# A change to a kernel

A Trainium2 kernel in Tile for eight cores. Each change is traced through the code before it is run; then its result is given, and at the end why.

## The inputs

From the reference program:

~~~python
kernel_name = 'mk_adj_resnorm_d2_adj_r2_402dfb'
_drawn_inputs = setup_float32
def setup_float32(seed: int=0):
    np.random.seed(seed)
    _w = jnp.asarray
    def _rec_inputs():
        import jax
        import jax.numpy as jnp
        _gk = jax.random.key(0)
        x = -0.0005207 + 1.001 * jax.random.normal(jax.random.fold_in(_gk, 1), (8192, 128), jnp.float32)
        _a = jax.random.bernoulli(jax.random.fold_in(_gk, 2), 0.000976562, (8192, 8192))
        _a = jnp.logical_or(_a, jnp.swapaxes(_a, -1, -2))
        _a = jnp.logical_or(_a, jnp.eye(8192, dtype=bool))
        _af = _a.astype(jnp.float32)
        _af = _af * jax.random.uniform(jax.random.fold_in(_gk, 3), (8192, 8192), jnp.float32, 0.05, 1)
        adj = _af
        return (x, adj)
    x, adj = _rec_inputs()
    def _L0_gnn_setup():
        import jax, jax.numpy as jnp
        import numpy as np
        N = 8192
        F_IN = 128
        F_OUT = 128
        key = jax.random.key(0)
        k1, k2, k3, k4 = jax.random.split(key, 4)
        x = jax.random.normal(k1, (N, F_IN), dtype=jnp.float32)
        adj = jax.random.uniform(k2, (N, N), dtype=jnp.float32)
        bound = 1.0 / np.sqrt(2 * F_IN)
        W = jax.random.uniform(k3, (F_OUT, 2 * F_IN), minval=-bound, maxval=bound, dtype=jnp.float32)
        b = jax.random.uniform(k4, (F_OUT,), minval=-bound, maxval=bound, dtype=jnp.float32)
        return {'x': x, 'adj': adj, 'W': W, 'b': b}
    _L0_gnn_all = _L0_gnn_setup()
    _L0_gnn_in = {k: v for k, v in _L0_gnn_all.items() if k in ('W', 'b')}
    del _L0_gnn_all
    def _L1_gnn_setup():
        import jax, jax.numpy as jnp
        import numpy as np
        N = 4096
        IN_DIM = 128
        OUT_DIM = 128
        EDGE_P = 0.002
        key = jax.random.key(0)
        k1, k2, k3, k4 = jax.random.split(key, 4)
        H = jax.random.normal(k1, (N, IN_DIM), dtype=jnp.float32)
        A = (jax.random.uniform(k2, (N, N)) < EDGE_P).astype(jnp.float32)
        limit = np.sqrt(6.0 / (IN_DIM + OUT_DIM)).astype(np.float32)
        W = jax.random.uniform(k3, (OUT_DIM, IN_DIM), minval=-limit, maxval=limit, dtype=jnp.float32)
        bound = 1.0 / np.sqrt(IN_DIM)
        b = jax.random.uniform(k4, (OUT_DIM,), minval=-bound, maxval=bound, dtype=jnp.float32)
        return {'H': H, 'A': A, 'W': W, 'b': b}
    _L1_gnn_all = _L1_gnn_setup()
    _L1_gnn_in = {k: v for k, v in _L1_gnn_all.items() if k in ('W', 'b')}
    del _L1_gnn_all
    return {'x': x, 'adj': adj, 'L0_gnn_W': _L0_gnn_in['W'], 'L0_gnn_b': _L0_gnn_in['b'], 'L1_gnn_W': _L1_gnn_in['W'], 'L1_gnn_b': _L1_gnn_in['b']}
def setup_float32(seed=0):
    import zlib
    import numpy as np
    out = dict(_drawn_inputs(seed))
    spreads = {}
    factors = {}
    for name, (base, spread) in spreads.items():
        noise = np.random.default_rng([zlib.crc32(name.encode()), seed]).standard_normal(out[name].shape)
        drawn = base * np.exp(spread * noise) if base else spread * noise
        out[name] = jnp.asarray(drawn.astype(out[name].dtype))
    for name, factor in factors.items():
        out[name] = (out[name] * factor).astype(out[name].dtype)
    return out
def setup_inputs():
    return {k: jnp.asarray(v).astype(jnp.bfloat16) for k, v in setup_float32(0).items()}
~~~

## The kernel

This version passes the check below.

~~~python
import concourse.bass as bass
from concourse import mybir
from concourse.libnrt import (
    PhysicalAddress,
    get_dma_mask_from_physical,
    logical_to_physical_core_id,
)
from concourse.masks import make_identity
BF = mybir.dt.bfloat16
F32 = mybir.dt.float32
U32 = mybir.dt.uint32
ACTF = mybir.ActivationFunctionType
ALU = mybir.AluOpType
NCH = 8
GROUPS = [list(range(8))]
def input_shard_spec():
    return {"adj": (("core_a", "core_b", "hbm"), None)}
def kernel(tc, ins, outs):
    nc = tc.nc
    x, adj, out = ins["x"], ins["adj"], outs[0]
    W0, b0 = ins["L0_gnn_W"], ins["L0_gnn_b"]
    W1, b1 = ins["L1_gnn_W"], ins["L1_gnn_b"]
    out_v = out[:, :].rearrange("(p k s) f -> k p (s f)", p=128, k=8)
    from contextlib import ExitStack
    with ExitStack() as st:
        big = st.enter_context(tc.sbuf_pool(name="big", bufs=1))
        wk = st.enter_context(tc.sbuf_pool(name="wk", bufs=2))
        hp = st.enter_context(tc.sbuf_pool(name="hp", bufs=2))
        ps_l0 = st.enter_context(tc.psum_pool(name="psl0", bufs=2))
        ps_l1 = st.enter_context(tc.psum_pool(name="psl1", bufs=4))
        ps_e = st.enter_context(tc.psum_pool(name="pse", bufs=2))
        adjT = [big.tile([128, 32, 128], U32, name=f"adjT{k}") for k in range(NCH)]
        xc = big.tile([128, 64 * 130], BF, name="xc")
        land = big.tile([128, 8192], BF, name="land")
        xT = big.tile([128, 8, 128], BF, name="xT")
        x1 = big.tile([128, 8, 128], BF, name="x1")
        hwn = big.tile([128, 8, 128], BF, name="hwn")
        ident = big.tile([128, 128], BF, name="ident")
        wsT = big.tile([128, 128], BF, name="wsT")
        wnT = big.tile([128, 128], BF, name="wnT")
        w1T = big.tile([128, 128], BF, name="w1T")
        ones = big.tile([1, 128], BF, name="ones")
        brow = big.tile([1, 258], BF, name="brow")
        dinv = big.tile([128, 8], F32, name="dinv")
        epsc = big.tile([128, 1], F32, name="epsc")
        def scratch(k, lo, n):
            return adjT[k][:, :, :].rearrange("p a b -> p (a b)").bitcast(BF)[:, lo:lo + n]
        wn = scratch(3, 1024, 256)
        w1n = scratch(3, 1280, 128)
        wz = scratch(2, 0, 512)
        xs = [scratch(4, 512 * j, 512) for j in range(16)]
        xcv = xc[:, :].rearrange("p (s f) -> p s f", f=130)
        oall = xT
        ogd = nc.dram_tensor("ogd", [8192, 128], BF)
        ogd_v = ogd[:, :].rearrange("(p k s) f -> k p (s f)", p=128, k=8)
        gath = ogd[:, :].rearrange("(r p k s) f -> k r p (s f)", r=8, p=16, k=8)
        xall = x[:, :].rearrange("(p s) f -> p s f", p=128)
        xv = scratch(5, 0, 8192).rearrange("p (s f) -> p s f", f=128)
        adjf = adj[:, :].rearrange("(p k b g) c -> k g b p c", p=16, k=8, b=2, g=4)[0]
        adjv = adj[:, :].rearrange("(p k b g) c -> k b p g c", p=16, k=8, b=2, g=4)
        ring = [big.tile([128, 8192], BF, name=f"raw{j}")[:, :] for j in range(2)]
        ring += [scratch(7, 0, 8192), scratch(6, 0, 8192)]
        raws = {}
        def loadx(h):
            nc.sync.dma_start(out=xv[:, 16 * h:16 * h + 16, :], in_=xall[:, 16 * h:16 * h + 16, :])
        def load(k):
            raw = raws[k] = ring[(0, 1, 2, 3, 0, 1, 2, 0)[k]]
            raw3 = raw.rearrange("p (g c) -> p g c", g=4)
            if k == 0:
                for g in range(4):
                    for q in range(4):
                        eng = nc.gpsimd if q == 3 else nc.sync
                        eng.dma_start(out=raw[32 * q:32 * q + 32, 2048 * g:2048 * g + 2048],
                                      in_=adjf[g][:, :, 2048 * q:2048 * (q + 1)])
                return
            for h in range(2):
                for q in range(4):
                    for b in range(2):
                        nc.sync.dma_start(
                            out=raw3[32 * q + 16 * b:32 * q + 16 * b + 16, 2 * h:2 * h + 2, :],
                            in_=adjv[k, b][:, 2 * h:2 * h + 2, 2048 * q:2048 * (q + 1)])
        def tr(k, g):
            src = raws[k][:, 2048 * g:2048 * g + 2048].bitcast(U32).rearrange("p (a c) -> p c a", c=32)
            dst = adjT[k][:, :, :].rearrange(
                "p c (i b g) -> p g c b i", i=16, b=2, g=4)[:, g]
            nc.vector.transpose(out=dst, in_=src)
        def lhs(k, s):
            return adjT[k][:, s // 2, :].bitcast(BF).rearrange(
                "p (i e) -> p e i", e=2)[:, s % 2, :]
        def yT(j):
            pt = ps_l1.tile([128, 512], BF, name="yt", tag="l1")
            for i in range(4):
                nc.tensor.transpose(pt[:, 128 * i:128 * i + 128], xv[:, 4 * j + i, :], ident[:, :])
            nc.vector.tensor_copy(xs[j], pt[:, :])
        def yM(j):
            py = ps_l1.tile([128, 512], F32, name="yp", tag="l1")
            for i in range(4):
                nc.tensor.matmul(py[:, 128 * i:128 * i + 128], lhsT=xs[j][:, 128 * i:128 * i + 128],
                                 rhs=wnT[:, :], start=True, stop=True)
            dst = xcv[:, 4 * j:4 * j + 4, 0:128]
            src = py[:, :].rearrange("p (s f) -> p s f", f=128)
            nc.scalar.copy(dst, src)
        def ysteps(lo, hi):
            for j in range(lo, hi + 2):
                if j < hi:
                    yT(j)
                if lo <= j - 2 < hi:
                    yM(j - 2)
        z0 = {}
        def l0(k, lo, hi):
            if lo == 0:
                z0[k] = ps_l0.tile([128, 129], F32, name="l0acc")
                nc.tensor.matmul(z0[k][:, :], lhsT=ones[:, :], rhs=brow[:, 0:129], start=True, stop=False)
            for s in range(lo, hi):
                nc.tensor.matmul(z0[k][:, :], lhsT=lhs(k, s), rhs=xcv[:, s, 0:129],
                                 start=False, stop=False)
            if hi == 64:
                nc.tensor.matmul(z0[k][:, 0:128], lhsT=xT[:, k, :], rhs=wsT[:, :], start=False, stop=True)
        e1v = {}
        def e1a(k):
            stats = wk.tile([128, 6], F32, name="stats")
            mv = wk.tile([128, 2], F32, name="mv")
            dm = wk.tile([128, 1], F32, name="dm")
            sd = wk.tile([128, 2], F32, name="sd2")
            nc.vector.bn_stats(stats[:, :], z0[k][:, 0:128])
            nc.vector.tensor_scalar(dm[:, :], z0[k][:, 128:129], 1e-34, None, op0=ALU.max)
            nc.vector.bn_aggr(mv[:, :], stats[:, :])
            nc.scalar.activation(sd[:, 1:2], dm[:, :], ACTF.Sqrt)
            nc.scalar.activation(sd[:, 0:1], mv[:, 1:2], ACTF.Sqrt, bias=epsc[:, :])
            e1v[k] = (mv, sd)
        def e1b(k):
            mv, sd = e1v[k]
            rs = wk.tile([128, 2], F32, name="rs2")
            nc.vector.reciprocal(rs[:, :], sd[:, :])
            nc.vector.tensor_scalar(x1[:, k, :], z0[k][:, 0:128], mv[:, 0:1], rs[:, 0:1],
                                    op0=ALU.subtract, op1=ALU.mult)
            nc.vector.scalar_tensor_tensor(dinv[:, k:k + 1], z0[k][:, 128:129], 0.0, rs[:, 1:2],
                                           op0=ALU.is_gt, op1=ALU.mult)
        x1Ts = {}
        def e2(k):
            pt = ps_e.tile([128, 128], BF, name="pe_t", tag="pse")
            nc.tensor.transpose(pt[:, :], x1[:, k, :], ident[:, :])
            x1T = x1Ts[k] = wk.tile([128, 128], BF, name="x1T")
            nc.scalar.copy(x1T[:, :], pt[:, :])
        def e3(k):
            h = ps_e.tile([128, 128], F32, name="pe_h", tag="pse")
            nc.tensor.matmul(h[:, :], lhsT=ones[:, :], rhs=brow[:, 129:257], start=True, stop=False)
            nc.tensor.matmul(h[:, :], lhsT=x1Ts[k][:, :], rhs=w1T[:, :], start=False, stop=True)
            nc.scalar.activation(hwn[:, k, :], h[:, :], ACTF.Copy, scale=dinv[:, k:k + 1])
            hb = hp.tile([16, 1024], BF, name="hb", tag="hb")
            nc.gpsimd.dma_start(out=hb[:, :], in_=hwn[:, k, :])
            inc = c2.remote_dma_broadcast_einops(
                land[:, 1024 * k:1024 * (k + 1)], hb[:, :], remote_sem=c2.sems[k],
                repeat="R p f -> S (R p) f")
            c2.wait_inc(c2.sems[k], inc, acquire=[land[:, 1024 * k:1024 * (k + 1)]])
        bank = {}
        home = [0, 1, 2, 3, 0, 1, 6, 7]
        def acc(a):
            return bank[home[a]][:, 256 * (a in (4, 5)):256 * (a in (4, 5)) + 128]
        def l1(a, b, last):
            first = home[a] not in bank
            if a in (6, 7) and first:
                bank[a] = ps_l0.tile([128, 128], F32, name="l1late", tag="l0acc")
            elif first:
                bank[a] = ps_l1.tile([128, 512], F32, name="l1acc", tag="l1")
            if last:
                nc.tensor.matmul(acc(a), lhsT=ident[:, :], rhs=hwn[:, a, :],
                                 start=False, stop=False)
            for s in range(8):
                nc.tensor.matmul(acc(a), lhsT=lhs(a, 8 * b + s),
                                 rhs=land[:, 1024 * b + 128 * s:1024 * b + 128 * (s + 1)],
                                 start=(first and s == 0), stop=(last and s == 7 and a > 1))
        fv = {}
        def finA(a):
            y = wk.tile([128, 128], F32, name="t")
            stats = wk.tile([128, 6], F32, name="fstats")
            mv = wk.tile([128, 2], F32, name="fmv")
            sd = wk.tile([128, 1], F32, name="fsd")
            nc.scalar.activation(y[:, :], acc(a), ACTF.Relu, scale=dinv[:, a:a + 1])
            nc.vector.tensor_add(y[:, :], y[:, :], x1[:, a, :])
            nc.vector.bn_stats(stats[:, :], y[:, :])
            nc.vector.bn_aggr(mv[:, :], stats[:, :])
            nc.scalar.activation(sd[:, :], mv[:, 1:2], ACTF.Sqrt, bias=epsc[:, :])
            fv[a] = (y, mv, sd)
        def finB(a):
            y, mv, sd = fv[a]
            rs = wk.tile([128, 1], F32, name="frs")
            nc.vector.reciprocal(rs[:, :], sd[:, :])
            nc.vector.tensor_scalar(oall[:, a, :], y[:, :], mv[:, 0:1], rs[:, :],
                                    op0=ALU.subtract, op1=ALU.mult)
        def gather():
            for arm in tc.SwitchCoreId([mybir.EngineType.Pool, mybir.EngineType.SP], n=256):
                first = arm.logical - arm.logical % 8
                to = logical_to_physical_core_id(first, arm.node_id_4, trn_type="TRN2")
                pa = PhysicalAddress.from_phys(to)
                r = arm.logical % 8
                mask = get_dma_mask_from_physical(arm.pa.phys, to)
                total = 0
                for j in range(8):
                    src = logical_to_physical_core_id(first + j, arm.node_id_4, trn_type="TRN2")
                    total += bin(get_dma_mask_from_physical(src, to)).count("1")
                for a in range(8):
                    c3.remote_dma(gath[a][r], oall[:, a, :], remote_sem=c3.sems[a], pid=pa.pnc,
                                  routing_id=pa.rid, dma_engine_mask=mask)
                if r == 0:
                    for a in range(8):
                        c3.wait_inc(c3.sems[a], total, acquire=[gath[a][j] for j in range(8)])
                        nc.sync.dma_start(out=out_v[a], in_=ogd_v[a])
        def dummies(n, src):
            pw = ps_e.tile([128, 512], F32, name="pw", tag="pse")
            for _ in range(n):
                nc.tensor.matmul(pw[:, :], lhsT=src[:, 0:128], rhs=src, start=True, stop=True)
        ET = mybir.EngineType
        with tc.manual_schedule(engines={ET.PE, ET.DVE, ET.Activation, ET.SP}):
            nc.scalar.dma_start(out=wn, in_=W0[:, :])
            for h in range(4):
                loadx(h)
            nc.vector.memset(wz, 1.0)
            dummies(8, wz)
            nc.vector.memset(epsc[:, :], 1e-5)
            nc.vector.memset(ones[:, :], 1.0)
            nc.vector.memset(brow[:, 128:129], 1.0)
            nc.vector.memset(xcv[:, :, 128:130], 1.0)
            warm = wk.tile([128, 1], F32, name="warm")
            nc.scalar.activation(warm[:, :], epsc[:, :], ACTF.Sqrt)
            make_identity(nc, ident[:, :])
            nc.gpsimd.dma_start(out=w1n, in_=W1[:, :])
            pid = nc.gpsimd.partition_id()
            nc.gpsimd.dma_start(out=brow[:, 0:128], in_=b0.rearrange("(o f) -> o f", o=1))
            nc.gpsimd.dma_start(out=brow[:, 129:257], in_=b1.rearrange("(o f) -> o f", o=1))
            pt = ps_e.tile([128, 256], BF, name="pe_t", tag="pse")
            nc.tensor.transpose(pt[:, 0:128], wn[:, 128:256], ident[:, :])
            nc.tensor.transpose(pt[:, 128:256], wn[:, 0:128], ident[:, :])
            nc.scalar.copy(wnT[:, :], pt[:, 0:128])
            nc.vector.tensor_add(wsT[:, :], pt[:, 128:256], ident[:, :])
            load(0)
            ysteps(0, 16)
            pt = ps_e.tile([128, 128], BF, name="pe_t", tag="pse")
            nc.tensor.transpose(pt[:, :], w1n, ident[:, :])
            nc.scalar.copy(w1T[:, :], pt[:, :])
            nc.gpsimd.tensor_copy(
                xT[:, :, :].rearrange("p k (a s) -> p k s a", s=8),
                scratch(4, 0, 8192).rearrange("p (k s a) -> p k s a", k=8, s=8)[:, :, :, bass.ds(pid * 16, 16)])
            for g in range(4):
                tr(0, g)
            dummies(9, xc[:, 0:512])
            st2 = ExitStack()
            c2 = st2.enter_context(tc.collective(replica_groups=GROUPS, shared_outs=[land[:]], sems=8))
            st3 = ExitStack()
            c3 = None
            INF = 1e9
            ORD = (0, 4, 1, 5, 2, 3, 6, 7)
            MM = 0.0665
            end = [14.3, 20.7, 27.1, 34.4, 41.7, 49.0, 56.2, 63.5]
            arr = [[e - 3.2 + 1.05, e + 1.05] for e in end]
            trdone = [[17.8] * 4] + [[INF] * 4 for _ in range(7)]
            l0end = [INF] * 8
            e1a_t, e1b_t = [INF] * 8, [INF] * 8
            e2_t, e3_t, land_t = [INF] * 8, [INF] * 8, [INF] * 8
            l1end, finA_t, finB_t = [INF] * 8, [INF] * 8, [INF] * 8
            done = [set() for _ in range(8)]
            prev_user = {4: 0, 5: 1, 6: 2, 7: 4}
            state = {"k0": 0, "seg": 0, "ntr": 4}
            nload, idle = 1, 0.0
            pe_free, dve_free, t = 17.9, 17.9, 17.9
            def pick_pe():
                for k in range(8):
                    if e1b_t[k] + 0.15 <= t and e2_t[k] == INF:
                        e2(k)
                        e2_t[k] = t + 0.07
                        return 0.07
                    if e2_t[k] + 0.45 <= t and e3_t[k] == INF:
                        e3(k)
                        e3_t[k] = t + 0.14
                        land_t[k] = t + 0.14 + 0.35 + 6.3
                        return 0.14
                if state["seg"] or (state["k0"] < 8 and max(trdone[state["k0"]]) + 0.1 <= t):
                    k, sg = state["k0"], state["seg"]
                    l0(k, 16 * sg, 16 * sg + 16)
                    if sg == 3:
                        l0end[k] = t + 16 * MM
                        state["k0"], state["seg"] = k + 1, 0
                    else:
                        state["seg"] = sg + 1
                    return 16 * MM
                for a in ORD:
                    if max(trdone[a]) + 0.1 > t:
                        continue
                    if a in (4, 5) and a - 4 not in bank:
                        continue
                    if a in (6, 7) and e1b_t[a] + 0.1 > t:
                        continue
                    left = [b for b in range(8) if b not in done[a]]
                    ok = [b for b in left if land_t[b] <= t and (len(left) > 1 or e3_t[a] + 0.4 <= t)]
                    if ok:
                        last = len(left) == 1
                        l1(a, ok[0], last)
                        done[a].add(ok[0])
                        if last and a > 1:
                            l1end[a] = t + 9 * MM
                            if a in (4, 5):
                                assert len(done[a - 4]) == 8
                                l1end[a - 4] = l1end[a]
                        return (8 + last) * MM
                return 0
            def pick_dve():
                for k in range(8):
                    if e1a_t[k] + 0.45 <= t and e1b_t[k] == INF:
                        e1b(k)
                        e1b_t[k] = t + 0.65
                        return 0.75
                for k in range(8):
                    if l0end[k] + 0.1 <= t and e1a_t[k] == INF:
                        e1a(k)
                        e1a_t[k] = t + 0.45
                        return 0.45
                for a in ORD:
                    if finA_t[a] + 0.4 <= t and finB_t[a] == INF:
                        finB(a)
                        finB_t[a] = t + 0.45
                        return 0.45
                for a in ORD:
                    if l1end[a] + 0.5 <= t and finA_t[a] == INF:
                        finA(a)
                        finA_t[a] = t + 0.7
                        return 0.7
                n = state["ntr"]
                if n < 32 and arr[n // 4][n % 4 // 2] <= t:
                    tr(n // 4, n % 4)
                    trdone[n // 4][n % 4] = t + 1.135
                    state["ntr"] = n + 1
                    return 1.135
                return 0
            while any(f == INF for f in finB_t):
                while nload < 8 and t >= end[nload] - 9.5 and (
                        nload not in prev_user or trdone[prev_user[nload]][3] < INF):
                    load(nload)
                    nload += 1
                if pe_free <= t:
                    d = pick_pe()
                    if d:
                        idle = 0.0
                        pe_free = t + d
                    else:
                        idle += 0.01
                        if idle > 0.5 and state["k0"] < 8:
                            dummies(1, xc[:, 0:512])
                            idle = 0.0
                            pe_free = t + 0.27
                if dve_free <= t:
                    d = pick_dve()
                    if d:
                        dve_free = t + d
                if c3 is None and e3_t[7] < INF:
                    st2.close()
                    c3 = st3.enter_context(
                        tc.collective(replica_groups=GROUPS, shared_outs=[ogd[:, :]], sems=8))
                t += 0.01
            gather()
            st3.close()
~~~

## The check

Each version is built for the chip and then run in the instruction-level simulator with its race detector on. The run must end, and the outputs must be finite and agree with the reference within bounds. A version can fail by a data race, a semaphore race, a deadlock, NaN or inf, wrong values, a read of memory that it has not written, or a refusal by the build. The simulator fills memory that was never written with NaN and refuses most reads of bytes that still belong to an earlier tile. Tile gives a tile its slot at its first write; tiles of one tag take their slots in the order in which the code first writes them, while other ready work may be reordered; a deadlock over slots is found when the kernel is built.

## Change 1, to the kernel above

~~~diff
--- before.py
+++ after.py
@@ -20,6 +20,8 @@
     x, adj, out = ins["x"], ins["adj"], outs[0]
     W0, b0 = ins["L0_gnn_W"], ins["L0_gnn_b"]
     W1, b1 = ins["L1_gnn_W"], ins["L1_gnn_b"]
+    ORD = (0, 4, 1, 5, 2, 3, 6, 7)
+    out_own = out[0:1024, :].rearrange("(p k s) f -> k p (s f)", p=16, k=8)
     out_v = out[:, :].rearrange("(p k s) f -> k p (s f)", p=128, k=8)
     from contextlib import ExitStack
     with ExitStack() as st:
@@ -170,13 +172,15 @@
                 nc.tensor.matmul(acc(a), lhsT=lhs(a, 8 * b + s),
                                  rhs=land[:, 1024 * b + 128 * s:1024 * b + 128 * (s + 1)],
                                  start=(first and s == 0), stop=(last and s == 7 and a > 1))
-        fv = {}
+        fv, fy = {}, {}
+        def finR(a):
+            y = fy[a] = ring[1][:, 256 * a:256 * a + 256].bitcast(F32)
+            nc.scalar.activation(y[:, :], acc(a), ACTF.Relu, scale=dinv[:, a:a + 1])
         def finA(a):
-            y = wk.tile([128, 128], F32, name="t")
-            stats = wk.tile([128, 6], F32, name="fstats")
-            mv = wk.tile([128, 2], F32, name="fmv")
-            sd = wk.tile([128, 1], F32, name="fsd")
-            nc.scalar.activation(y[:, :], acc(a), ACTF.Relu, scale=dinv[:, a:a + 1])
+            y = fy[a]
+            stats = wk.tile([128, 6], F32, name="fstats", bufs=3)
+            mv = wk.tile([128, 2], F32, name="fmv", bufs=3)
+            sd = wk.tile([128, 1], F32, name="fsd", bufs=3)
             nc.vector.tensor_add(y[:, :], y[:, :], x1[:, a, :])
             nc.vector.bn_stats(stats[:, :], y[:, :])
             nc.vector.bn_aggr(mv[:, :], stats[:, :])
@@ -189,23 +193,28 @@
             nc.vector.tensor_scalar(oall[:, a, :], y[:, :], mv[:, 0:1], rs[:, :],
                                     op0=ALU.subtract, op1=ALU.mult)
         def gather():
-            for arm in tc.SwitchCoreId([mybir.EngineType.Pool, mybir.EngineType.SP], n=256):
+            ET = mybir.EngineType
+            for arm in tc.SwitchCoreId([ET.Pool, ET.SP], n=256):
                 first = arm.logical - arm.logical % 8
                 to = logical_to_physical_core_id(first, arm.node_id_4, trn_type="TRN2")
                 pa = PhysicalAddress.from_phys(to)
                 r = arm.logical % 8
                 mask = get_dma_mask_from_physical(arm.pa.phys, to)
+                if r:
+                    for a in ORD:
+                        c3.remote_dma(gath[a][r], oall[:, a, :], remote_sem=c3.sems[a], pid=pa.pnc,
+                                      routing_id=pa.rid, dma_engine_mask=mask)
+                    continue
                 total = 0
-                for j in range(8):
+                for j in range(1, 8):
                     src = logical_to_physical_core_id(first + j, arm.node_id_4, trn_type="TRN2")
                     total += bin(get_dma_mask_from_physical(src, to)).count("1")
-                for a in range(8):
-                    c3.remote_dma(gath[a][r], oall[:, a, :], remote_sem=c3.sems[a], pid=pa.pnc,
-                                  routing_id=pa.rid, dma_engine_mask=mask)
-                if r == 0:
-                    for a in range(8):
-                        c3.wait_inc(c3.sems[a], total, acquire=[gath[a][j] for j in range(8)])
-                        nc.sync.dma_start(out=out_v[a], in_=ogd_v[a])
+                c3.wait_entry_barrier(synchronizes=[gath[a][1] for a in range(8)])
+                for a in ORD:
+                    nc.gpsimd.dma_start(out=out_own[a], in_=oall[:, a, :])
+                for a in ORD:
+                    c3.wait_inc(c3.sems[a], total, acquire=[gath[a][j] for j in range(1, 8)])
+                    nc.sync.dma_start(out=out_v[a][16:128], in_=ogd_v[a][16:128])
         def dummies(n, src):
             pw = ps_e.tile([128, 512], F32, name="pw", tag="pse")
             for _ in range(n):
@@ -249,7 +258,6 @@
             st3 = ExitStack()
             c3 = None
             INF = 1e9
-            ORD = (0, 4, 1, 5, 2, 3, 6, 7)
             MM = 0.0665
             end = [14.3, 20.7, 27.1, 34.4, 41.7, 49.0, 56.2, 63.5]
             arr = [[e - 3.2 + 1.05, e + 1.05] for e in end]
@@ -257,12 +265,12 @@
             l0end = [INF] * 8
             e1a_t, e1b_t = [INF] * 8, [INF] * 8
             e2_t, e3_t, land_t = [INF] * 8, [INF] * 8, [INF] * 8
-            l1end, finA_t, finB_t = [INF] * 8, [INF] * 8, [INF] * 8
+            l1end, finR_t, finA_t, finB_t = [INF] * 8, [INF] * 8, [INF] * 8, [INF] * 8
             done = [set() for _ in range(8)]
             prev_user = {4: 0, 5: 1, 6: 2, 7: 4}
             state = {"k0": 0, "seg": 0, "ntr": 4}
             nload, idle = 1, 0.0
-            pe_free, dve_free, t = 17.9, 17.9, 17.9
+            pe_free, dve_free, act_free, t = 17.9, 17.9, 17.9, 17.9
             def pick_pe():
                 for k in range(8):
                     if e1b_t[k] + 0.15 <= t and e2_t[k] == INF:
@@ -272,7 +280,7 @@
                     if e2_t[k] + 0.45 <= t and e3_t[k] == INF:
                         e3(k)
                         e3_t[k] = t + 0.14
-                        land_t[k] = t + 0.14 + 0.35 + 6.3
+                        land_t[k] = t + 0.14 + 0.35 + (6.3 if t < 62 else 4.2)
                         return 0.14
                 if state["seg"] or (state["k0"] < 8 and max(trdone[state["k0"]]) + 0.1 <= t):
                     k, sg = state["k0"], state["seg"]
@@ -320,7 +328,7 @@
                         finB_t[a] = t + 0.45
                         return 0.45
                 for a in ORD:
-                    if l1end[a] + 0.5 <= t and finA_t[a] == INF:
+                    if finR_t[a] + 0.45 <= t and finA_t[a] == INF:
                         finA(a)
                         finA_t[a] = t + 0.7
                         return 0.7
@@ -347,6 +355,13 @@
                             dummies(1, xc[:, 0:512])
                             idle = 0.0
                             pe_free = t + 0.27
+                if act_free <= t:
+                    for a in ORD:
+                        if l1end[a] + 0.1 <= t and finR_t[a] == INF:
+                            finR(a)
+                            finR_t[a] = t
+                            act_free = t + 0.3
+                            break
                 if dve_free <= t:
                     d = pick_dve()
                     if d:
~~~

### Trace

1. Hunks in order.
 - `ORD` moves to the top of `kernel`; `out_own` is a new view of output rows 0 to 1023.
 - `finA` is split: `finR` does the Relu on ACT into `ring[1][:, 256*a:256*a+256].bitcast(F32)`. Tag `t` leaves `wk`; `fstats`, `fmv`, `fsd` get `bufs=3`.
 - `gather`: cores with `r` nonzero only send. Core 0 sends nothing, calls `c3.wait_entry_barrier`, writes its own rows from `oall`, waits on `c3.sems[a]` with a smaller `total`, and copies partitions 16 to 127 of each chunk.
 - The second `ORD` goes; `finR_t` and `act_free` appear.
 - `land_t` uses 4.2 in place of 6.3 from t = 62.
 - `finA` is gated on `finR_t`; the main loop gets an ACT picker.

2. Names. `ORD` is bound in `kernel` before any nested function runs, so `gather`, `pick_pe` and `pick_dve` all see it. `ET` inside `gather` is local and assigned before `SwitchCoreId([ET.Pool, ET.SP], n=256)`. `act_free` is read and written in the loop body of `kernel` itself, not in a nested function, so no unbound local arises.

3. The new `y`. 256 bf16 elements are 512 bytes, viewed as [128, 128] F32, starting at byte 512·a, which is a multiple of 4. For a = 7 the slice is columns 1792 to 2047 of 8192, in bounds. The eight slices are disjoint. Both the ACT write and the DVE in-place add are on SBUF.

4. Does `ring[1]` still hold live adjacency data? The table `(0, 1, 2, 3, 0, 1, 2, 0)` gives `ring[1]` to loads 1 and 5. Their readers are `tr(1, g)` and `tr(5, g)`. A `finR(a)` needs `l1end[a]`, hence all eight `b` done, hence `land_t[7]` finite, hence `e3(7)`, which follows `l0(7)`. DVE transposes are taken in order `n`, so `tr(5, 3)` is issued before `tr(7, 0)`. All uses go through the same tile `raw1`, so the write waits by tracked dependence for those reads that share its bytes. No later load touches `ring[1]`. `finR` fully writes its slice before `tensor_add` reads it.

5. PSUM reads by `finR`. For a = 4, `l1end[4]` is set at its last call and `l1end[0]` with it, after `assert len(done[a - 4]) == 8`. Can the new `land_t` break the assert? When chunk 4 takes its last `b`, every land time is at or below `t`. `ORD` looks at 0 before 4, and 0's transposes and `e3_t[0] + 0.4` are long past, so 0 would have been taken had anything been left. The same holds for 1 and 5. Thus `finR(0)` is emitted after all matmuls into the shared bank, and PE's writes against ACT's read are ordered by Tile, which serializes a same-bank pair of two engines within one tile. `finR(4)` and `finR(0)` are both on ACT.

6. Late accumulators. `l1late` for 6 and 7 shares tag `l0acc` with two slots. The gate `e1b_t[a] + 0.1 > t` keeps chunk 6 out until `e1b(6)` is emitted. If late6 comes before `z0[7]`, it takes the slot of `z0[5]`, and `z0[7]` takes that of `z0[6]`, whose readers are already emitted. Late7 then follows `e1b(7)` and takes the slot that `z0[7]` frees. If late6 comes after `z0[7]`, the slot of `z0[6]` is free after `e1b(6)` and the other after `e1b(7)`. The earlier `land_t` does not alter this.

7. Does 4.2 change correctness? `land_t` only decides emission order. `l1(a, b)` is emitted after `e3(b)`, which contains `c2.wait_inc` on `land`. An early matmul stalls on that wait. The remote `e3(b)` it needs lies earlier in the same program on every core, so no cross-core cycle forms.

8. `wk` slots. Suppose `finA` at t = 0 ends at 0.7 with `finA_t` 0.7; `finB` becomes ready at 1.1. A second `finA` may run at 0.7 to 1.4; then `finB` of the first goes at 1.4. Two are outstanding, at most, against three slots. `fsd` and `fmv` are read last in `finB`, so the reuse comes after emitted readers. Space falls: two 512-byte `t` slots leave, and three tiny slots come. Is `bufs=` legal on a tile? Its signature is not printed; per-tag slots make it plausible.

9. ACT queue order. `finR(a)` waits for PE only. Any Sqrt of an earlier `finA` queued behind it waits a little longer. Emission order is itself a consistent order for all operations, so a cycle among ACT, DVE and PE does not arise. Relu needs scale `dinv[:, a:a+1]`, written by `e1b(a)` before `e2(a)`, well earlier.

10. Core 0's own rows. `out_own[a]` has row p·64 + 8a + s for p in 0..15, the same map as `out_v[a][0:16]`. Source `oall[:, a, :]` is [128, 128] with partition q = 8p + s; flattened it matches [16, 1024]. Is the shape difference accepted? `nc.gpsimd.dma_start(out=hb[:, :], in_=hwn[:, k, :])` has the same pair of shapes in the same function. The dtype matches: `ogd` is BF and is copied to `out` on the sync queue, where the Trainium skill's DMA page allows no cast, so `out` is bf16 too. The SBUF side takes its partitions from dim 0 only. `finB(a)` writes `oall` before, a tracked read.

11. Remaining rows. `out_v[a][16:128]` is rows 1024 and up; with `out_own` this covers 8192 rows once. `gath[a][r]` is p' = 16r + p, so ranks 1 to 7 fill exactly `ogd_v[a][16:128]`. Partitions 0 to 15 of `ogd` are now never written and never read.

12. Semaphore count. Each of cores 1 to 7 sends once per `a` with its mask to core 0. `total` now sums j = 1..7, matching the removed self send. Each `a` has its own `c3.sems[a]`, so changing the order of `a` to `ORD` on both sides mixes no increments.

13. Entry barrier. Previously every core's sends could carry the wait for peers. Core 0 has no send now; is its wait lost? `c3.wait_entry_barrier(synchronizes=[gath[a][1] for a in range(8)])` stands in its place. Each later `wait_inc` acquires `gath[a][j]` for j from 1, so it overlaps `gath[a][1]` and is ordered behind the barrier. The senders keep `remote_dma` unchanged. The method's body is not printed; nothing visible contradicts it.

14. The `continue` passes to the next arm as the end of the body did before. Pool DMAs in core 0's arm only parallel the SP DMAs already confined to that arm.

15. Weighing. The riskiest new access is the remote fill of `ogd` on core 0 without its own send; the barrier call plus the reduced `total` close it as far as printed lines reach. The reuse of `ring[1]` closes by the transposes all preceding `e3(7)`. No fault was found; the forecast is a pass, with the doubt in the unseen barrier method.

Verdict before the run: it passes the check (chance of passing: 80 in 100).

### Result

The version passed the check.

## Why change 1 passed

A near version deadlocked:

~~~text
concourse.bass_interp.DeadlockException: Deadlock detected!
Tile t_1674 (needed by I-1675, InstActivation from kernel.py::178) is waiting for a slot of tag 't' (without tag= or offset=, a tile's tag is its name) of pool 'wk' (bufs=2); all of that tag's slots are held by t_1662, t_1664.
If the tiles on a line above must be live at the same time, raise bufs= for their tag or give some of them another tag.
Core 0, ins I-1696, InstActivation from kernel.py::187 deadlocked waiting for instruction I-1675, InstActivation from kernel.py::178 to start in instruction I-1696
[cut]
~~~

From that version to this one:

~~~diff
--- before.py
+++ after.py
@@ -175,11 +175,11 @@
         fv, fy = {}, {}
         def finR(a):
-            y = fy[a] = wk.tile([128, 128], F32, name="t")
+            y = fy[a] = ring[1][:, 256 * a:256 * a + 256].bitcast(F32)
             nc.scalar.activation(y[:, :], acc(a), ACTF.Relu, scale=dinv[:, a:a + 1])
         def finA(a):
             y = fy[a]
-            stats = wk.tile([128, 6], F32, name="fstats")
-            mv = wk.tile([128, 2], F32, name="fmv")
-            sd = wk.tile([128, 1], F32, name="fsd")
+            stats = wk.tile([128, 6], F32, name="fstats", bufs=3)
+            mv = wk.tile([128, 2], F32, name="fmv", bufs=3)
+            sd = wk.tile([128, 1], F32, name="fsd", bufs=3)
             nc.vector.tensor_add(y[:, :], y[:, :], x1[:, a, :])
             nc.vector.bn_stats(stats[:, :], y[:, :])
~~~

The place most likely to break is the split of Relu from the rest of `finA`. The ACT picker emits `finR(a)` after `l1end[a] + 0.1` and may repeat every 0.3, while `finA(a)` waits for `finR_t[a] + 0.45` and a free DVE. So a third Relu can stand on the ACT queue ahead of the `Sqrt` that belongs to the first of the three.

In the near version `y` was a `wk` tile named `t` with two slots. The message shows it: `t_1674`, needed by I-1675, waits while `t_1662` and `t_1664` hold both slots, and I-1696 waits for I-1675. Both are ACT activations; counted from the hunk's first line, 175, line 178 is the Relu of `finR` and line 187 the `Sqrt` of `finA`. A slot frees only after `finB` reads `y`; `finB` needs the reciprocal of `sd`, which that `Sqrt` writes, behind the blocked Relu.

Here `ring[1][:, 256 * a:256 * a + 256].bitcast(F32)` gives each `a` its own 512 bytes of an existing tile, so no Relu waits for a slot. The last users, `tr(5, g)`, are emitted earlier. The rule, from the message: tiles live at the same time need as many slots. In the kernel before the change Relu and `Sqrt` were emitted in one `finA` call, and the picker leaves at most two calls unfinished. `bufs=3` on the statistics is slack by that count; two slots there together with `y` in `ring[1]` were not run.

On a chip. No chip run of this version is shown, and a pass in the simulator leaves that open.

The trace in hindsight. The verdict holds, and steps 3 and 4 carry it: disjoint slices of 512 bytes, with the last readers of `ring[1]` emitted before any `finR`. Step 8 rightly counts two unfinished `finA` calls.

Step 9 concludes rightly for this version, but its reason, "Emission order is itself a consistent order for all operations, so a cycle among ACT, DVE and PE does not arise", is false as a general rule. It covers data dependences, not slots: in the near version a Relu emitted earlier needed a slot that a later `finB` releases. The trace never asked why `y` left the pool.

Step 8 on `bufs=` and step 13 on the barrier method rested on unprinted code; the pass settles that both are accepted by the check. Step 13 also speaks of `wait_inc` as an operation ordered behind the barrier; by default it executes nothing, and it is the later `nc.sync.dma_start` reads of the acquired `gath[a][j]` that wait for the count.

To carry over. When an operation that first writes a pooled tile is split off and emitted ahead of the rest of its chain on one in-order queue, count how many such tiles can be live before the first chain's release, and check that the release does not need a later instruction on that queue.
